# Conditional channel mixing, then a top-2 LoRA-expert linear layer with residual

A Trainium2 kernel in raw Bass, and a series of changes to it. Each change is traced through the code, then its result is given.

The prologue computes a small MLP and softmax from `cond`, forms the per-batch mixing matrices `agg` and bias rows, transposes `base_w` and the router, and splits these and the LoRA factors into `f32r` high and low parts. The main part runs 64 tiles of two batch rows each: TensorE mixes channels (`mix_chunk`), multiplies by the joint weight `w_hi`/`w_lo` (`main_chunk`) and applies the gated LoRA product (`up`). ScalarE makes the high parts, the exponentials and the stores, and VectorE makes the bias sums, the low parts, the top-2 routing and the final addition of `x`. `x_sb` and `mix_w` are rings of four slots, refilled by the sync queue after `out_ready` says that the slot's old tile is finished; before that, the bytes of `x_sb` serve as `mixk_raw`. All order between engines comes from counted semaphores.

## The reference

~~~python
import numpy as np
import jax
import jax.numpy as jnp
def _softmax(x, axis=-1):
    return jax.nn.softmax(x, axis=axis)
def _gelu(x):
    return jax.nn.gelu(x, approximate=True)
def _silu(x):
    return jax.nn.silu(x)
def _sigmoid(x):
    return jax.nn.sigmoid(x)
def _layernorm(x, axis=-1, eps=1e-05):
    m = jnp.mean(x, axis=axis, keepdims=True)
    v = jnp.var(x, axis=axis, keepdims=True)
    return (x - m) / jnp.sqrt(v + eps)
def _scatter_add(tgt, idx, src, axis=0):
    return tgt.at[idx].add(src)
def _segment_sum(src, seg, n):
    return jax.ops.segment_sum(src, seg, n)
kernel_name = 'mk_adaln_ffn_d1_seqx_r4_8b305b'
def setup_inputs(seed: int=0):
    np.random.seed(seed)
    _w = jnp.asarray
    def _rec_inputs():
        import jax
        import jax.numpy as jnp
        _rk = jax.random.key(seed)
        x = -0.000125 + 0.9999 * jax.random.normal(jax.random.fold_in(_rk, 1), (128, 64, 1024), jnp.float32)
        _lenS = 64 - jax.random.randint(jax.random.fold_in(_rk, 7), (128,), 0, max(1, 64 // 4) + 1, jnp.int32)
        _lenS2 = 64 - jax.random.randint(jax.random.fold_in(_rk, 8), (128,), 0, max(1, 64 // 4) + 1, jnp.int32)
        cond_128 = 0.0061147 + 1.02565 * jax.random.normal(jax.random.fold_in(_rk, 11), (128, 128), jnp.float32)
        return (x, cond_128)
    x, cond_128 = _rec_inputs()
    def _L0_cond_setup():
        import jax, jax.numpy as jnp
        import numpy as np
        K = 8
        T = 1.0
        D_EMBD = 128
        IN_C = 64
        OUT_C = 64
        BS = 32
        H = 1024
        HID = 128
        key = jax.random.key(seed)
        ks = jax.random.split(key, 10)
        s = lambda fan_in: 1.0 / np.sqrt(fan_in)
        return {'x': jax.random.normal(ks[0], (BS, IN_C, H), dtype=jnp.float32), 'embedding': jax.random.normal(ks[1], (BS, D_EMBD), dtype=jnp.float32), 'W0': jax.random.normal(ks[2], (D_EMBD, HID), dtype=jnp.float32) * s(D_EMBD), 'b0': jnp.zeros((HID,), dtype=jnp.float32), 'W1': jax.random.normal(ks[3], (HID, HID), dtype=jnp.float32) * s(HID), 'b1': jnp.zeros((HID,), dtype=jnp.float32), 'W2': jax.random.normal(ks[4], (HID, K), dtype=jnp.float32) * s(HID), 'b2': jnp.zeros((K,), dtype=jnp.float32), 'weight': jax.random.normal(ks[5], (K, OUT_C, IN_C, 1), dtype=jnp.float32) * s(IN_C), 'bias_k': jax.random.normal(ks[6], (K, OUT_C), dtype=jnp.float32) * 0.1}
    _L0_cond_all = _L0_cond_setup()
    _L0_cond_in = {k: v for k, v in _L0_cond_all.items() if k in ('W0', 'b0', 'W1', 'b1', 'W2', 'b2', 'weight', 'bias_k')}
    del _L0_cond_all
    def _L0_ffn_setup():
        import jax, jax.numpy as jnp
        import numpy as np
        R = 16
        ALPHA = 32
        SCALING = ALPHA / R
        E = 8
        TOP_K = 2
        key = jax.random.key(seed)
        ks = jax.random.split(key, 5)
        B, S, D = (4, 512, 1024)
        x = jax.random.normal(ks[0], (B, S, D), dtype=jnp.float32)
        base_W = jax.random.normal(ks[1], (D, D), dtype=jnp.float32) * 0.02
        router_W = jax.random.normal(ks[2], (E, D), dtype=jnp.float32) * 0.02
        lora_A = jax.random.normal(ks[3], (E, D, R), dtype=jnp.float32) * 0.02
        lora_B = jax.random.normal(ks[4], (E, R, D), dtype=jnp.float32) * 0.02
        return {'x': x, 'base_W': base_W, 'router_W': router_W, 'lora_A': lora_A, 'lora_B': lora_B}
    _L0_ffn_all = _L0_ffn_setup()
    _L0_ffn_in = {k: v for k, v in _L0_ffn_all.items() if k in ('base_W', 'router_W', 'lora_A', 'lora_B')}
    del _L0_ffn_all
    return {'x': x, 'cond_128': cond_128, 'L0_cond_W0': _L0_cond_in['W0'], 'L0_cond_b0': _L0_cond_in['b0'], 'L0_cond_W1': _L0_cond_in['W1'], 'L0_cond_b1': _L0_cond_in['b1'], 'L0_cond_W2': _L0_cond_in['W2'], 'L0_cond_b2': _L0_cond_in['b2'], 'L0_cond_weight': _L0_cond_in['weight'], 'L0_cond_bias_k': _L0_cond_in['bias_k'], 'L0_ffn_base_W': _L0_ffn_in['base_W'], 'L0_ffn_router_W': _L0_ffn_in['router_W'], 'L0_ffn_lora_A': _L0_ffn_in['lora_A'], 'L0_ffn_lora_B': _L0_ffn_in['lora_B']}
def reference(x, cond_128, L0_cond_W0, L0_cond_b0, L0_cond_W1, L0_cond_b1, L0_cond_W2, L0_cond_b2, L0_cond_weight, L0_cond_bias_k, L0_ffn_base_W, L0_ffn_router_W, L0_ffn_lora_A, L0_ffn_lora_B):
    import jax
    import jax.numpy as jnp
    def _L0_cond_ref(x, embedding, W0, b0, W1, b1, W2, b2, weight, bias_k):
        import jax, jax.numpy as jnp
        import numpy as np
        K = 8
        T = 1.0
        D_EMBD = 128
        IN_C = 64
        OUT_C = 64
        BS = 32
        H = 1024
        HID = 128
        h = jax.nn.gelu(embedding @ W0 + b0, approximate=False)
        h = jax.nn.gelu(h @ W1 + b1, approximate=False)
        att = jax.nn.softmax((h @ W2 + b2) / T, axis=-1)
        agg_w = jnp.einsum('bk,koi->boi', att, weight[..., 0])
        agg_b = att @ bias_k
        out = jnp.einsum('boi,bih->boh', agg_w, x) + agg_b[:, :, None]
        return out
    def _L0_ffn_ref(x, base_W, router_W, lora_A, lora_B):
        import jax, jax.numpy as jnp
        import numpy as np
        R = 16
        ALPHA = 32
        SCALING = ALPHA / R
        E = 8
        TOP_K = 2
        base = jnp.einsum('bsd,od->bso', x, base_W)
        logits = jnp.einsum('bsd,ed->bse', x, router_W)
        probs = jax.nn.softmax(logits.astype(jnp.float32), axis=-1)
        top_vals, top_idx = jax.lax.top_k(probs, TOP_K)
        rw = top_vals / jnp.sum(top_vals, axis=-1, keepdims=True)
        w_dense = jnp.sum(jax.nn.one_hot(top_idx, E, dtype=rw.dtype) * rw[..., None], axis=-2).astype(x.dtype)
        mid = jnp.einsum('bsd,edr->bser', x, lora_A)
        mid = mid * w_dense[..., None]
        inc = jnp.einsum('bser,erd->bsd', mid, lora_B)
        return base + inc * SCALING
    x = x + _L0_ffn_ref(_L0_cond_ref(x, cond_128, L0_cond_W0, L0_cond_b0, L0_cond_W1, L0_cond_b1, L0_cond_W2, L0_cond_b2, L0_cond_weight, L0_cond_bias_k), L0_ffn_base_W, L0_ffn_router_W, L0_ffn_lora_A, L0_ffn_lora_B)
    return x
_drawn_inputs = setup_inputs
def setup_inputs(seed=0):
    import zlib
    import numpy as np
    out = dict(_drawn_inputs(seed))
    spreads = {'L0_cond_b0': (0.0, 0.789), 'L0_cond_b1': (0.0, 0.468), 'L0_cond_b2': (0.0, 0.448)}
    factors = {}
    for name, (base, spread) in spreads.items():
        noise = np.random.default_rng([zlib.crc32(name.encode()), seed]).standard_normal(out[name].shape)
        drawn = base * np.exp(spread * noise) if base else spread * noise
        out[name] = jnp.asarray(drawn.astype(out[name].dtype))
    for name, factor in factors.items():
        out[name] = (out[name] * factor).astype(out[name].dtype)
    return out
~~~

## The kernel

This version passes the check below.

~~~python
import concourse.bass as bass
from concourse import mybir
from contextlib import ExitStack
def adaln_ffn_kernel(nc, x, cond, w0, b0, w1, b1, w2, b2, weight, bias_k, base_w, router_w, lora_a, lora_b, out):
    f32, f32r = mybir.dt.float32, mybir.dt.float32r
    ALU, ACT, AX = mybir.AluOpType, mybir.ActivationFunctionType, mybir.AxisListType
    B, C, D = x.shape
    P = 128
    PAR = P // C
    NT = B // PAR
    NC = D // P
    K = weight.shape[0]
    E, _, R = lora_a.shape
    ER = E * R
    NW = D + ER + E
    GW = -(-NW // 3 // 4) * 4
    GROUPS = [(0, GW), (GW, 2 * GW), (2 * GW, NW)]
    SIDE = D - 2 * GW
    SCALING = 32 / 16
    BANK = 512
    HALF = NC // 2
    XR = 4
    TOP = 2
    OG = BANK // B
    NA = C // PAR // OG
    Q = 32
    W_AFTER_AGG = {2: 2, 4: 3, 6: 4}
    W_LATE = 2 + len(W_AFTER_AGG)
    MK = 4
    x_t = x.rearrange("(t b) c d -> t (b c) d", b=PAR)
    out_t = out.rearrange("(t b) c d -> t (b c) d", b=PAR)
    bias_dram = nc.dram_tensor("bias_rows", [NT, PAR * C], f32)
    ctx = ExitStack()
    with ctx:
        def sb(name, shape, dt=f32):
            return ctx.enter_context(nc.sbuf_tensor(name, shape, dt))
        def sem(name):
            return ctx.enter_context(nc.semaphore(name))
        w_hi = sb("w_hi", [P, NC, NW], f32r)
        w_lo = sb("w_lo", [P, NC, NW], f32r)
        lb_hi = sb("lb_hi", [ER, D], f32r)
        lb_lo = sb("lb_lo", [ER, D], f32r)
        agg = sb("agg", [P, NT, C])
        x_sb = sb("x_sb", [P, XR, D])
        bias_sb = sb("bias_sb", [P, XR, P])
        mix_w = sb("mix_w", [P, XR, P])
        y_sum = sb("y_sum", [P, 2, BANK])
        y_hi = sb("y_hi", [P, 2, D], f32r)
        y_lo = sb("y_lo", [P, 2, D], f32r)
        out_sb = sb("out_sb", [P, 2, D])
        logits = sb("logits", [P, E])
        neg_max = sb("neg_max", [P, 1])
        beats = sb("beats", [P, E, 2 * E])
        ties = sb("ties", [P, E, E])
        earlier = sb("earlier", [P, E, E])
        rank = sb("rank", [P, E])
        chosen = sb("chosen", [P, E])
        exps = sb("exps", [P, E])
        picked = sb("picked", [P, E])
        total = sb("total", [P, 1])
        inv_total = sb("inv_total", [P, 1])
        gate = sb("gate", [P, E])
        mid = sb("mid", [P, ER])
        mid_hi = sb("mid_hi", [ER, P], f32r)
        mid_lo = sb("mid_lo", [ER, P], f32r)
        w_stage = sb("w_stage", [P, D // P, D])
        la_raw = sb("la_raw", [P, NC, E, R])
        lb_raw = out_sb[:, 0, :]
        rw_raw = out_sb[0:E, 1, :]
        mixk_raw = x_sb[:, :, :].rearrange("p s d -> p (s d)")
        mixk = sb("mixk", [P, C * C], f32r)
        att_rep = sb("att_rep", [P, P])
        att_parts = sb("att_parts", [P, B], f32r)
        ident = sb("ident", [P, P])
        warm = sb("warm", [P, 1])
        cond_sb = sb("cond_sb", [P, P])
        cond_t = sb("cond_t", [P, P])
        w0_sb, w1_sb = sb("w0_sb", [P, P]), sb("w1_sb", [P, P])
        w2_sb = sb("w2_sb", [P, K])
        b0_sb, b1_sb = sb("b0_sb", [P, 1]), sb("b1_sb", [P, 1])
        b2_sb = sb("b2_sb", [P, K])
        h1, h2 = sb("h1", [P, P]), sb("h2", [P, P])
        att = sb("att", [P, K])
        att_nm = sb("att_nm", [P, 1])
        att_sum = sb("att_sum", [P, 1])
        att_t = sb("att_t", [K, B])
        bk_sb = sb("bk_sb", [K, C])
        bias_rows = sb("bias_rows_sb", [B, C])
        acc = [[ctx.enter_context(nc.psum_tensor(f"acc{s}{h}", [P, BANK], f32)) for h in range(3)] for s in range(2)]
        y_ps = [ctx.enter_context(nc.psum_tensor(f"y_ps{h}", [P, BANK], f32)) for h in range(2)]
        side = [acc[s][2] for s in range(2)]
        MID = slice(SIDE, SIDE + ER)
        mid_ps = y_ps[1][:, 0:P]
        cond_in, mlp_in, mix_in, bk_in, rw_in, la_in, lb_in = (sem(n) for n in (
            "cond_in", "mlp_in", "mix_in", "bk_in", "rw_in", "la_in", "lb_in"))
        w_in = [sem(f"w_in{s}") for s in range(D // P)]
        zeros_set, consts_set = sem("zeros_set"), sem("consts_set")
        cond_on_pe, cond_t_ready = sem("cond_on_pe"), sem("cond_t_ready")
        mlp_mm, mlp_act, att_step, att_exp = sem("mlp_mm"), sem("mlp_act"), sem("att_step"), sem("att_exp")
        att_tr, att_t_ready, bias_mm, bias_ready, bias_out = (sem(n) for n in (
            "att_tr", "att_t_ready", "bias_mm", "bias_ready", "bias_out"))
        w_tr, w_hi_set, w_lo_set = sem("w_tr"), sem("w_hi_set"), sem("w_lo_set")
        rw_tr, rw_hi_set, rw_lo_set = sem("rw_tr"), sem("rw_hi_set"), sem("rw_lo_set")
        la_hi_set, la_lo_set, lb_hi_set, lb_lo_set = (sem(n) for n in (
            "la_hi_set", "la_lo_set", "lb_hi_set", "lb_lo_set"))
        mixk_zero, mixk_hi_set, mixk_set, att_hi_set, att_lo_set = (sem(n) for n in (
            "mixk_zero", "mixk_hi_set", "mixk_set", "att_hi_set", "att_lo_set"))
        agg_mm, agg_taken = sem("agg_mm"), sem("agg_taken")
        x_in = [sem(f"x_in{s}") for s in range(XR)]
        mix_w_in = [sem(f"mix_w_in{s}") for s in range(XR)]
        MIX_W = 16 * (PAR + 1)
        mixed, y_sum_ready, y_hi_ready, y_lo_ready = (sem(n) for n in (
            "mixed", "y_sum_ready", "y_hi_ready", "y_lo_ready"))
        main_done, route_step, exps_ready, mid_tr, mid_hi_ready, mid_lo_ready = (sem(n) for n in (
            "main_done", "route_step", "exps_ready", "mid_tr", "mid_hi_ready", "mid_lo_ready"))
        up_done, out_ready = sem("up_done"), sem("out_ready")
        out_stored = [sem(f"out_stored{s}") for s in range(2)]
        ROUTE = 12
        def from_tile(t, n):
            return t >= n if isinstance(t, int) else True
        def before_tile(t, n):
            return t < n if isinstance(t, int) else True
        def over_tiles(eng, body):
            for t in range(XR):
                body(t, t)
            with eng.Fori(1, NT // XR - 1) as i:
                for k in range(XR):
                    body(i * XR + k, k)
            for t in range(NT - XR, NT):
                body(t, t % XR)
        block = ctx.enter_context(nc.Block())
        @block.sync
        def _(sp):
            sp.dma_start(cond_sb[:, :], cond).then_inc(cond_in, 16)
            sp.dma_start(w0_sb[:, :], w0).then_inc(mlp_in, 16)
            sp.dma_start(b0_sb[:, :], b0.rearrange("(p a) -> p a", a=1)).then_inc(mlp_in, 16)
            sp.dma_start(w1_sb[:, :], w1).then_inc(mlp_in, 16)
            sp.dma_start(b1_sb[:, :], b1.rearrange("(p a) -> p a", a=1)).then_inc(mlp_in, 16)
            sp.dma_start(w2_sb[:, :], w2).then_inc(mlp_in, 16)
            sp.dma_start(b2_sb[:, :], b2.partition_broadcast(P)).then_inc(mlp_in, 16)
            sp.dma_start(bk_sb[:, :], bias_k).then_inc(bk_in, 16)
            for g in range(D // P):
                sp.dma_start(w_stage[:, g, :], base_w[g * P:(g + 1) * P, :]).then_inc(w_in[g], 16)
            def mixing_weights(t, k):
                for b in range(PAR):
                    part = slice(b * C, (b + 1) * C)
                    sp.dma_start(mix_w[part, k, part], agg[part, t, :]).then_inc(mix_w_in[k], 16)
                sp.dma_start(bias_sb[:, k, :], bias_dram[t, :].partition_broadcast(P)).then_inc(mix_w_in[k], 16)
            def load(t, k):
                sp.wait_ge(out_ready, 3 * (t - XR) + 3)
                sp.dma_start(x_sb[:, k, :], x_t[t, :, :]).then_inc(x_in[k], 16)
                mixing_weights(t, k)
            sp.wait_ge(mixk_set, MK)
            for k in range(XR):
                sp.dma_start(x_sb[:, k, :], x_t[k, :, :]).then_inc(x_in[k], 16)
            sp.wait_ge(bias_ready, 1)
            sp.dma_start(bias_dram.rearrange("t (b c) -> (t b) c", b=PAR), bias_rows[:, :]).then_inc(bias_out, 16)
            sp.wait_ge(bias_out, 16)
            sp.wait_ge(agg_taken, PAR * PAR * NA)
            sp.wait_ge(zeros_set, 4)
            for k in range(XR):
                mixing_weights(k, k)
            with sp.Fori(1, NT // XR) as i:
                for k in range(XR):
                    load(i * XR + k, k)
        @block.gpsimd
        def _(pool):
            nc.gpsimd.memset(ident[:, :], 0.0).then_inc(zeros_set, 1)
            nc.gpsimd.memset(earlier[:, :, :], 1.0).then_inc(zeros_set, 1)
            pool.wait_ge(zeros_set, 2)
            nc.gpsimd.affine_select(out=ident[:, :], in_=ident[:, :], compare_op=ALU.not_equal, fill=1.0,
                                    base=0, pattern=[[-1, P]], channel_multiplier=1).then_inc(consts_set, 1)
            nc.gpsimd.affine_select(out=earlier[:, :, :], in_=earlier[:, :, :], compare_op=ALU.is_gt, fill=0.0,
                                    base=0, pattern=[[1, E], [-1, E]], channel_multiplier=0).then_inc(consts_set, 1)
            nc.gpsimd.memset(mixk_raw[:, C * C // 2:], 0.0).then_inc(mixk_zero, 1)
            nc.gpsimd.memset(att_rep[:, :], 0.0).then_inc(zeros_set, 1)
            nc.gpsimd.memset(mix_w[:, :, :], 0.0).then_inc(zeros_set, 1)
            pool.dma_start(rw_raw[:, :], router_w).then_inc(rw_in, 16)
            for c in range(NC):
                pool.dma_start(la_raw[:, c, :, :],
                               lora_a[:, c * P:(c + 1) * P, :].rearrange("e p r -> p e r")).then_inc(la_in, 16)
            pool.dma_start(lb_raw[:, :], lora_b.rearrange("e r d -> (e r) d")).then_inc(lb_in, 16)
            pool.wait_ge(la_in, 16 * NC)
            la_v = la_raw[:, :, :, :].rearrange("p c e r -> p c (e r)")
            nc.gpsimd.tensor_copy(w_hi[:, :, D:D + ER], la_v).then_inc(la_hi_set, 1)
            pool.wait_ge(la_hi_set, 1)
            nc.gpsimd.tensor_tensor(w_lo[:, :, D:D + ER], la_v, w_hi[:, :, D:D + ER].bitcast(f32),
                                    ALU.subtract).then_inc(la_lo_set, 1)
            pool.wait_ge(lb_in, 16)
            nc.gpsimd.tensor_copy(lb_hi[:, :], lb_raw[:, :]).then_inc(lb_hi_set, 1)
            pool.wait_ge(lb_hi_set, 1)
            nc.gpsimd.tensor_tensor(lb_lo[:, :], lb_raw[:, :], lb_hi[:, :].bitcast(f32),
                                    ALU.subtract).then_inc(lb_lo_set, 1)
        @block.tensor
        def _(pe):
            def transpose_w(g):
                pe.wait_ge(w_in[g], 16)
                for h in range(2):
                    if g >= 2:
                        pe.wait_ge(w_lo_set, 2 * (g - 2) + h + 1)
                    for j in range(HALF):
                        c = h * HALF + j
                        last = nc.tensor.transpose(acc[g % 2][h][:, j * P:(j + 1) * P],
                                                   w_stage[:, g, c * P:(c + 1) * P], ident[:, :])
                    last.then_inc(w_tr, 1)
            def mixing_kernels(n):
                pe.wait_ge(mixk_set, n * MK // NA + 1)
                if n >= 2:
                    pe.wait_ge(agg_taken, PAR * PAR * (n - 1))
                for j in range(OG):
                    o = (OG * n + j) * PAR * C
                    last = nc.tensor.matmul(y_ps[n % 2][:, j * B:(j + 1) * B], mixk[:, o:o + PAR * C],
                                            att_parts[:, :], start=True, stop=True)
                last.then_inc(agg_mm, 1)
            pe.wait_ge(consts_set, 2)
            pe.wait_ge(cond_in, 16)
            nc.tensor.transpose(side[0][:, 0:P], cond_sb[:, :], ident[:, :]).then_inc(cond_on_pe, 1)
            pe.wait_ge(cond_t_ready, 1)
            pe.wait_ge(mlp_in, 16 * 6)
            nc.tensor.matmul(side[1][:, 0:P], w0_sb[:, :], cond_t[:, :], start=True, stop=True).then_inc(mlp_mm, 1)
            pe.wait_ge(mlp_act, 1)
            nc.tensor.matmul(side[0][:, 0:P], w1_sb[:, :], h1[:, :], start=True, stop=True).then_inc(mlp_mm, 1)
            pe.wait_ge(mlp_act, 2)
            nc.tensor.matmul(side[1][:, 0:K], h2[:, :], w2_sb[:, :], start=True, stop=True).then_inc(mlp_mm, 1)
            transpose_w(0)
            pe.wait_ge(att_step, 4)
            nc.tensor.transpose(side[0][:, 0:B], att_rep[:, :], ident[:, :]).then_inc(att_tr, 1)
            transpose_w(1)
            pe.wait_ge(bk_in, 16)
            pe.wait_ge(att_t_ready, 1)
            pe.wait_ge(att_lo_set, 2)
            nc.tensor.matmul(side[0][:, 0:C], att_t[:, :], bk_sb[:, :], start=True, stop=True).then_inc(bias_mm, 1)
            for n in range(NA):
                mixing_kernels(n)
                if n in W_AFTER_AGG:
                    transpose_w(W_AFTER_AGG[n])
            for g in range(W_LATE, D // P - 1):
                transpose_w(g)
            pe.wait_ge(rw_in, 16)
            for c in range(NC):
                last = nc.tensor.transpose(side[1][:, c * E:(c + 1) * E], rw_raw[:, c * P:(c + 1) * P],
                                           ident[0:E, 0:E])
            last.then_inc(rw_tr, 1)
            def mix_chunk(t, k, c):
                h, j = c // HALF, c % HALF
                if c == 0:
                    pe.wait_ge(x_in[k], (t - k) * (16 // XR) + 16)
                    pe.wait_ge(mix_w_in[k], (t - k) * (MIX_W // XR) + MIX_W)
                if j == 0:
                    if isinstance(t, int) and t == 0:
                        pe.wait_ge(agg_taken, PAR * PAR * NA)
                    else:
                        pe.wait_ge(y_sum_ready, 2 * (t - 1) + h + 1)
                    if h == 1 and from_tile(t, 2):
                        pe.wait_ge(mid_hi_ready, t - 1)
                        pe.wait_ge(mid_lo_ready, t - 1)
                last = nc.tensor.matmul(y_ps[h][:, j * P:(j + 1) * P], x_sb[:, k, c * P:(c + 1) * P], mix_w[:, k, :],
                                        start=True, stop=True)
                if j == HALF - 1:
                    last.then_inc(mixed, 1)
            def main_chunk(t, k, c):
                if c % HALF == 0:
                    pe.wait_ge(y_hi_ready, 2 * t + c // HALF + 1)
                    pe.wait_ge(y_lo_ready, 2 * t + c // HALF + 1)
                if c == 0 and from_tile(t, 2):
                    pe.wait_ge(out_ready, 3 * (t - 2) + 3)
                last = main_products(k, c, range(3))
                if c == NC - 1:
                    last.then_inc(main_done, 1)
            def main_products(k, c, groups):
                s = k % 2
                for y, w, first, final in ((y_hi, w_hi, True, False), (y_hi, w_lo, False, False),
                                           (y_lo, w_hi, False, True)):
                    for g in groups:
                        a, z = GROUPS[g]
                        last = nc.tensor.matmul(acc[s][g][:, 0:z - a], y[:, s, c * P:(c + 1) * P], w[:, c, a:z],
                                                start=(c == 0 and first), stop=(c == NC - 1 and final))
                return last
            def transpose_mid(t, k):
                pe.wait_ge(route_step, ROUTE * t + ROUTE)
                pe.wait_ge(y_sum_ready, 2 * min(t + 1, NT - 1) + 2 if isinstance(t, int) else 2 * t + 4)
                nc.tensor.transpose(mid_ps, mid[:, :], ident[:, :]).then_inc(mid_tr, 1)
            def up(t, k):
                pe.wait_ge(mid_hi_ready, t + 1)
                pe.wait_ge(mid_lo_ready, t + 1)
                for g in range(3):
                    up_group(k, g)
            def up_group(k, g):
                a, z = GROUPS[g][0], min(GROUPS[g][1], D)
                for m, w, final in ((mid_hi, lb_hi, False), (mid_hi, lb_lo, False), (mid_lo, lb_hi, True)):
                    last = nc.tensor.matmul(acc[k % 2][g][:, 0:z - a], m[:, :], w[:, a:z], start=False, stop=final,
                                            skip_group_check=True)
                last.then_inc(up_done, 1)
            for c in range(NC):
                mix_chunk(0, 0, c)
            transpose_w(D // P - 1)
            pe.wait_ge(w_hi_set, 2 * NC)
            pe.wait_ge(w_lo_set, 2 * NC)
            pe.wait_ge(rw_hi_set, 1)
            pe.wait_ge(rw_lo_set, 1)
            pe.wait_ge(la_lo_set, 1)
            pe.wait_ge(lb_lo_set, 1)
            def tile(t, k):
                if isinstance(t, int) and t == NT - 1:
                    return last_tile(t, k)
                for c in range(NC):
                    main_chunk(t, k, c)
                    mix_chunk(t + 1, (k + 1) % XR, c)
                    if c == 2 and from_tile(t, 1):
                        transpose_mid(t - 1, (k - 1) % XR)
                    if c == 4 and from_tile(t, 1):
                        up(t - 1, (k - 1) % XR)
            def last_tile(t, k):
                pe.wait_ge(out_ready, 3 * (t - 2) + 3)
                for g in (2, 1, 0):
                    for c in range(NC):
                        if g == 2 and c % HALF == 0:
                            pe.wait_ge(y_hi_ready, 2 * t + c // HALF + 1)
                            pe.wait_ge(y_lo_ready, 2 * t + c // HALF + 1)
                        last = main_products(k, c, (g,))
                        if g == 2 and c == NC - 1:
                            last.then_inc(main_done, 1)
                            transpose_mid(t - 1, (k - 1) % XR)
                        if g == 1 and c == HALF:
                            up(t - 1, (k - 1) % XR)
                        if g == 0 and c == HALF:
                            transpose_mid(t, k)
                    if g == 0:
                        pe.wait_ge(mid_hi_ready, t + 1)
                        pe.wait_ge(mid_lo_ready, t + 1)
                        for u in (2, 1, 0):
                            up_group(k, u)
            over_tiles(pe, tile)
        @block.scalar
        def _(act):
            nc.scalar.activation(warm[:, :], nc.const_aps.tensor(0.0, (P, 1)), ACT.Gelu)
            act.wait_ge(mixk_zero, 2)
            for q in range(P // Q):
                act.dma_start(mixk_raw[q * Q:q * Q + K, :],
                              weight.rearrange("k o i a -> k (o i a)")).then_inc(mix_in, 16)
            def take_w(g):
                for h in range(2):
                    act.wait_ge(w_tr, 2 * g + h + 1)
                    nc.scalar.activation(w_hi[:, h * HALF:(h + 1) * HALF, g * P:(g + 1) * P],
                                         acc[g % 2][h][:, :].rearrange("p (c n) -> p c n", c=HALF),
                                         ACT.Copy).then_inc(w_hi_set, 1)
            act.wait_ge(mlp_mm, 1)
            nc.scalar.activation(h1[:, :], side[1][:, 0:P], ACT.Gelu, bias=b0_sb[:, :]).then_inc(mlp_act, 1)
            act.wait_ge(mlp_mm, 2)
            nc.scalar.activation(h2[:, :], side[0][:, 0:P], ACT.Gelu, bias=b1_sb[:, :]).then_inc(mlp_act, 1)
            nc.scalar.activation(warm[:, :], nc.const_aps.tensor(0.0, (P, 1)), ACT.Exp)
            act.wait_ge(att_step, 2)
            nc.scalar.activation(exps[:, :], att[:, :], ACT.Exp, bias=att_nm[:, :],
                                 accum_out=att_sum[:, :]).then_inc(att_exp, 1)
            take_w(0)
            act.wait_ge(att_tr, 1)
            nc.scalar.activation(att_parts[:, :], side[0][:, 0:B], ACT.Copy).then_inc(att_hi_set, 1)
            take_w(1)
            def take_agg(n):
                act.wait_ge(agg_mm, n + 1)
                for o in range(PAR):
                    for b in range(PAR):
                        src = y_ps[n % 2][o * C:(o + 1) * C, :].rearrange("i (j t b) -> i b t j", j=OG, b=PAR)
                        dst = agg[b * C:(b + 1) * C, :, :].rearrange("i t (n j o) -> i n o t j", j=OG, o=PAR)
                        nc.scalar.copy(dst[:, n, o, :, :], src[:, b, :, :]).then_inc(agg_taken, 1)
            for n in range(NA):
                take_agg(n)
                if n in W_AFTER_AGG:
                    take_w(W_AFTER_AGG[n])
            for g in range(W_LATE, D // P - 1):
                take_w(g)
            act.wait_ge(rw_tr, 1)
            nc.scalar.activation(w_hi[:, :, D + ER:NW], side[1][:, 0:NC * E].rearrange("p (c e) -> p c e", c=NC),
                                 ACT.Copy).then_inc(rw_hi_set, 1)
            take_w(D // P - 1)
            def split_y(t, k, h):
                act.wait_ge(y_sum_ready, 2 * t + h + 1)
                if from_tile(t, 2):
                    act.wait_ge(main_done, t - 1)
                nc.scalar.activation(y_hi[:, k % 2, h * BANK:(h + 1) * BANK], y_sum[:, h, :],
                                     ACT.Copy).then_inc(y_hi_ready, 1)
            def exponents(t, k):
                act.wait_ge(route_step, ROUTE * t + 2)
                nc.scalar.activation(exps[:, :], logits[:, :], ACT.Exp, bias=neg_max[:, :]).then_inc(exps_ready, 1)
            def split_mid(t, k):
                act.wait_ge(mid_tr, t + 1)
                if from_tile(t, 1):
                    act.wait_ge(up_done, 3 * t)
                nc.scalar.activation(mid_hi[:, :], mid_ps, ACT.Copy).then_inc(mid_hi_ready, 1)
            split_y(0, 0, 0)
            def tile(t, k):
                if from_tile(t, 1):
                    exponents(t - 1, (k - 1) % XR)
                split_y(t, k, 1)
                if from_tile(t, 1):
                    split_mid(t - 1, (k - 1) % XR)
                if before_tile(t, NT - 1):
                    split_y(t + 1, (k + 1) % XR, 0)
                if isinstance(t, int) and t == NT - 1:
                    exponents(t, k)
                if from_tile(t, 1):
                    store(t - 1, (k - 1) % XR)
            def store(t, k):
                act.wait_ge(out_ready, 3 * t + 3)
                act.dma_start(out_t[t, :, :], out_sb[:, k % 2, :]).then_inc(out_stored[k % 2], 16)
            over_tiles(act, tile)
            split_mid(NT - 1, (NT - 1) % XR)
            for n, g in enumerate((2, 1, 0)):
                a, z = GROUPS[g][0], min(GROUPS[g][1], D)
                act.wait_ge(out_ready, 3 * (NT - 1) + n + 1)
                act.dma_start(out_t[NT - 1, :, a:z], out_sb[:, (NT - 1) % 2, a:z]).then_inc(out_stored[1], 16)
            act.wait_ge(out_stored[0], 16 * (NT // 2))
            act.wait_ge(out_stored[1], 16 * (NT // 2 - 1 + 3))
        @block.vector
        def _(dve):
            def take_w(g):
                for h in range(2):
                    dve.wait_ge(w_hi_set, 2 * g + h + 1)
                    w = (slice(None), slice(h * HALF, (h + 1) * HALF), slice(g * P, (g + 1) * P))
                    nc.vector.tensor_tensor(w_lo[w], acc[g % 2][h][:, :].rearrange("p (c n) -> p c n", c=HALF),
                                            w_hi[w].bitcast(f32), ALU.subtract).then_inc(w_lo_set, 1)
            nc.vector.memset(mixk_raw[:, :C * C // 2], 0.0).then_inc(mixk_zero, 1)
            dve.wait_ge(cond_on_pe, 1)
            nc.vector.tensor_copy(cond_t[:, :], side[0][:, 0:P]).then_inc(cond_t_ready, 1)
            dve.wait_ge(mlp_mm, 3)
            nc.vector.tensor_tensor(att[:, :], side[1][:, 0:K], b2_sb[:, :], ALU.add).then_inc(att_step, 1)
            dve.wait_ge(att_step, 1)
            nc.vector.tensor_reduce(att_nm[:, :], att[:, :], AX.X, ALU.max, negate=True).then_inc(att_step, 1)
            dve.wait_ge(att_exp, 1)
            nc.vector.reciprocal(att_sum[:, :], att_sum[:, :]).then_inc(att_step, 1)
            dve.wait_ge(att_step, 3)
            dve.wait_ge(zeros_set, 3)
            nc.vector.tensor_scalar(att_rep[:, :].rearrange("b (q k) -> b q k", k=Q)[:, :, 0:K],
                                    exps[:, :].unsqueeze(1).broadcast_to([B, P // Q, K]), att_sum[:, :], None,
                                    ALU.mult).then_inc(att_step, 1)
            def split_mixk(m):
                cols = slice(m * C * C // MK, (m + 1) * C * C // MK)
                nc.vector.tensor_copy(mixk[:, cols], mixk_raw[:, cols]).then_inc(mixk_hi_set, 1)
                dve.wait_ge(mixk_hi_set, m + 1)
                nc.vector.tensor_tensor(mixk[2 * Q:, cols], mixk_raw[2 * Q:, cols], mixk[2 * Q:, cols].bitcast(f32),
                                        ALU.subtract).then_inc(mixk_set, 1)
            dve.wait_ge(mix_in, 16 * P // Q)
            split_mixk(0)
            dve.wait_ge(att_hi_set, 1)
            nc.vector.tensor_copy(att_t[:, :], side[0][0:K, 0:B]).then_inc(att_t_ready, 1)
            for q in (1, 3):
                rows = slice(q * Q, (q + 1) * Q)
                nc.vector.tensor_tensor(att_parts[rows, :], side[0][rows, 0:B], att_parts[rows, :].bitcast(f32),
                                        ALU.subtract).then_inc(att_lo_set, 1)
            take_w(0)
            dve.wait_ge(bias_mm, 1)
            nc.vector.tensor_copy(bias_rows[:, :], side[0][:, 0:C]).then_inc(bias_ready, 1)
            split_mixk(1)
            take_w(1)
            split_mixk(2)
            take_w(2)
            split_mixk(3)
            for g in range(3, D // P - 1):
                take_w(g)
            dve.wait_ge(rw_hi_set, 1)
            rw = (slice(None), slice(None), slice(D + ER, NW))
            nc.vector.tensor_tensor(w_lo[rw], side[1][:, 0:NC * E].rearrange("p (c e) -> p c e", c=NC),
                                    w_hi[rw].bitcast(f32), ALU.subtract).then_inc(rw_lo_set, 1)
            take_w(D // P - 1)
            def add_bias(t, k, h):
                if h == 0:
                    dve.wait_ge(mix_w_in[k], (t - k) * (MIX_W // XR) + MIX_W)
                dve.wait_ge(mixed, 2 * t + h + 1)
                nc.vector.tensor_tensor(y_sum[:, h, :].rearrange("p (c r) -> p c r", c=HALF),
                                        y_ps[h][:, :].rearrange("p (c r) -> p c r", c=HALF),
                                        bias_sb[:, k, :].unsqueeze(1).broadcast_to([P, HALF, P]),
                                        ALU.add).then_inc(y_sum_ready, 1)
            def split_y(t, k, h):
                dve.wait_ge(y_hi_ready, 2 * t + h + 1)
                cols = slice(h * BANK, (h + 1) * BANK)
                nc.vector.tensor_tensor(y_lo[:, k % 2, cols], y_sum[:, h, :], y_hi[:, k % 2, cols].bitcast(f32),
                                        ALU.subtract).then_inc(y_lo_ready, 1)
            def route_logits(t, k):
                dve.wait_ge(main_done, t + 1)
                nc.vector.tensor_copy(logits[:, :], side[k % 2][:, SIDE + ER:SIDE + ER + E]).then_inc(route_step, 1)
                dve.wait_ge(route_step, ROUTE * t + 1)
                nc.vector.tensor_reduce(neg_max[:, :], logits[:, :], AX.X, ALU.max, negate=True).then_inc(route_step, 1)
            def route_choice(t, k):
                other = logits[:, :].unsqueeze(1).broadcast_to([P, E, E])
                own = logits[:, :].unsqueeze(2).broadcast_to([P, E, E])
                nc.vector.tensor_tensor(beats[:, :, 0:E], other, own, ALU.is_gt).then_inc(route_step, 1)
                nc.vector.tensor_tensor(ties[:, :, :], other, own, ALU.is_equal).then_inc(route_step, 1)
                dve.wait_ge(route_step, ROUTE * t + 4)
                nc.vector.tensor_tensor(beats[:, :, E:2 * E], ties[:, :, :], earlier[:, :, :],
                                        ALU.mult).then_inc(route_step, 1)
                dve.wait_ge(route_step, ROUTE * t + 5)
                nc.vector.tensor_reduce(rank[:, :], beats[:, :, :], AX.X, ALU.add).then_inc(route_step, 1)
                dve.wait_ge(route_step, ROUTE * t + 6)
                nc.vector.tensor_scalar(chosen[:, :], rank[:, :], float(TOP), None, ALU.is_lt).then_inc(route_step, 1)
            def route_weigh(t, k):
                dve.wait_ge(route_step, ROUTE * t + 7)
                dve.wait_ge(exps_ready, t + 1)
                nc.vector.tensor_tensor(picked[:, :], exps[:, :], chosen[:, :], ALU.mult).then_inc(route_step, 1)
                dve.wait_ge(route_step, ROUTE * t + 8)
                nc.vector.tensor_reduce(total[:, :], picked[:, :], AX.X, ALU.add).then_inc(route_step, 1)
                dve.wait_ge(route_step, ROUTE * t + 9)
                nc.vector.reciprocal(inv_total[:, :], total[:, :]).then_inc(route_step, 1)
                dve.wait_ge(route_step, ROUTE * t + 10)
                nc.vector.tensor_scalar(gate[:, :], picked[:, :], inv_total[:, :], SCALING,
                                        ALU.mult, ALU.mult).then_inc(route_step, 1)
                dve.wait_ge(route_step, ROUTE * t + 11)
                if from_tile(t, 1):
                    dve.wait_ge(mid_tr, t)
                nc.vector.tensor_tensor(mid[:, :].rearrange("p (e r) -> p e r", e=E),
                                        side[k % 2][:, MID].rearrange("p (e r) -> p e r", e=E),
                                        gate[:, :].unsqueeze(2).broadcast_to([P, E, R]),
                                        ALU.mult).then_inc(route_step, 1)
            def split_mid(t, k):
                dve.wait_ge(mid_hi_ready, t + 1)
                nc.vector.tensor_tensor(mid_lo[:, :], mid_ps, mid_hi[:, :].bitcast(f32),
                                        ALU.subtract).then_inc(mid_lo_ready, 1)
            def add_x(t, k, groups=(0, 1, 2)):
                if from_tile(t, 2):
                    dve.wait_ge(out_stored[k % 2], 8 * (t - k % 2))
                for n, g in enumerate(groups):
                    a, z = GROUPS[g][0], min(GROUPS[g][1], D)
                    dve.wait_ge(up_done, 3 * t + n + 1)
                    nc.vector.tensor_tensor(out_sb[:, k % 2, a:z], acc[k % 2][g][:, 0:z - a], x_sb[:, k, a:z],
                                            ALU.add).then_inc(out_ready, 1)
            add_bias(0, 0, 0)
            split_y(0, 0, 0)
            def tile(t, k):
                if from_tile(t, 1):
                    route_logits(t - 1, (k - 1) % XR)
                add_bias(t, k, 1)
                if from_tile(t, 1):
                    route_choice(t - 1, (k - 1) % XR)
                    route_weigh(t - 1, (k - 1) % XR)
                split_y(t, k, 1)
                if from_tile(t, 1):
                    split_mid(t - 1, (k - 1) % XR)
                if before_tile(t, NT - 1):
                    add_bias(t + 1, (k + 1) % XR, 0)
                    split_y(t + 1, (k + 1) % XR, 0)
                if isinstance(t, int) and t == NT - 1:
                    route_logits(t, k)
                    route_choice(t, k)
                    route_weigh(t, k)
                if from_tile(t, 1):
                    add_x(t - 1, (k - 1) % XR)
            over_tiles(dve, tile)
            last = (NT - 1, (NT - 1) % XR)
            split_mid(*last)
            add_x(*last, groups=(2, 1, 0))
    return nc
_INS = ['x', 'cond_128', 'L0_cond_W0', 'L0_cond_b0', 'L0_cond_W1', 'L0_cond_b1', 'L0_cond_W2', 'L0_cond_b2',
        'L0_cond_weight', 'L0_cond_bias_k', 'L0_ffn_base_W', 'L0_ffn_router_W', 'L0_ffn_lora_A', 'L0_ffn_lora_B']
def kernel(**inputs):
    import numpy as np
    import concourse.bacc as bacc
    from concourse.bass_utils import run_bass_kernel_spmd
    nc = bacc.Bacc("TRN2", target_bir_lowering=False, num_devices=1)
    arrays, args = {}, []
    for name in _INS:
        a = np.ascontiguousarray(inputs[name])
        arrays[f"in_{name}"] = a
        args.append(nc.dram_tensor(f"in_{name}", a.shape, mybir.dt.from_np(a.dtype), kind="ExternalInput").ap())
    shape = inputs['x'].shape
    args.append(nc.dram_tensor("out", shape, mybir.dt.float32, kind="ExternalOutput").ap())
    adaln_ffn_kernel(nc, *args)
    r = run_bass_kernel_spmd(nc, [arrays], core_ids=[0])
    return r.results[0]["out"]
~~~

## The check

Each version is built for the chip and then run in the instruction-level simulator with its race detector on. The run must end, and the outputs must be finite and agree with the reference within bounds. A version can fail by a data race (a PSUM bank conflict among them), a semaphore race, a deadlock, NaN or inf, wrong values, a read of memory that it has not written, or a refusal by the build. The simulator fills memory that was never written with NaN and refuses most reads of bytes that still belong to an earlier tile.

## Change 1, to the kernel above

~~~diff
--- before.py
+++ after.py
@@ -151,8 +151,7 @@
                 sp.dma_start(x_sb[:, k, :], x_t[t, :, :]).then_inc(x_in[k], 16)
                 mixing_weights(t, k)
             sp.wait_ge(mixk_set, MK)
-            for k in range(XR):
-                sp.dma_start(x_sb[:, k, :], x_t[k, :, :]).then_inc(x_in[k], 16)
+            sp.dma_start(x_sb[:, 0, :], x_t[0, :, :]).then_inc(x_in[0], 16)
             sp.wait_ge(bias_ready, 1)
             sp.dma_start(bias_dram.rearrange("t (b c) -> (t b) c", b=PAR), bias_rows[:, :]).then_inc(bias_out, 16)
             sp.wait_ge(bias_out, 16)
~~~

The prologue after the `mixk_set` wait now loads only slot 0 of `x_sb` in place of all `XR` slots. Two things are to be checked: whether each of `x_in[1]` to `x_in[3]` can reach the 16 that `mix_chunk` awaits for tiles 1 to 3, and whether slots 1 to 3 hold those tiles when `mix_chunk` and `add_x` read them.

The only prologue load of a tile into `x_sb` is now `sp.dma_start(x_sb[:, 0, :], x_t[0, :, :]).then_inc(x_in[0], 16)`; the later `for k in range(XR):` calls just `mixing_weights(k, k)`. The next line that adds to `x_in[1]` is inside `load(5, 1)`, behind `load(4, 0)`, which waits for `out_ready` at 3. TensorE in `tile(0, 0)` runs `main_chunk(0, 0, 0)` and then `mix_chunk(1, 1, 0)`, which awaits `x_in[1]` at 0 * 4 + 16 = 16 while it holds 0. The first three increments of `out_ready` come from `add_x(0, 0)`, which needs `up_done`, and TensorE calls `up(0, 0)` only in tile 1.

So SP waits for VectorE, VectorE for TensorE, and TensorE for SP. `mixed` stays at 2, which holds `add_bias(1, 1, 0)`; `y_sum_ready` stays at 2, which holds ScalarE's `split_y(1, 1, 0)`.

Slots 1 to 3 still hold `mixk_raw`, the flattened view of `x_sb`. That is a second fault, but the wait in `mix_chunk` stands before the read and halts TensorE first.

Verdict: it deadlocks.

Result: the version deadlocked.

~~~text
DeadlockException: Deadlock detected!
simulate(): machine quiescent with 19 timeline(s) still parked — deadlock:
  core 0 I-1870: parked on SemWait { wait: SyncWait { sync_type: semaphore, id: 154, ant_name: Some("y_sum_ready"), wait_mode: sem_ge_imm, wait_value: Some(3), wait_reg: None }, receive_overhead_ns: 8 }
  core 0 I-1872: parked on DeviceAcquire { device: Engine { engine: Activation, component: WAIT_STAGE }, role: OTHER, parts: DeviceParts { mask: 65535, mode: 0 } }
  core 0 I-1874: parked on DeviceAcquire { device: Engine { engine: Activation, component: WAIT_STAGE }, role: OTHER, parts: DeviceParts { mask: 65535, mode: 0 } }
  core 0 I-1876: parked on DeviceAcquire { device: Engine { engine: Activation, component: WAIT_STAGE }, role: OTHER, parts: DeviceParts { mask: 65535, mode: 0 } }
[cut]
~~~

## Change 2, to the kernel above

~~~diff
--- before.py
+++ after.py
@@ -91,8 +91,9 @@
         side = [acc[s][2] for s in range(2)]
         MID = slice(SIDE, SIDE + ER)
         mid_ps = y_ps[1][:, 0:P]
-        cond_in, mlp_in, mix_in, bk_in, rw_in, la_in, lb_in = (sem(n) for n in (
-            "cond_in", "mlp_in", "mix_in", "bk_in", "rw_in", "la_in", "lb_in"))
+        cond_in, mix_in, bk_in, rw_in, la_in, lb_in = (sem(n) for n in (
+            "cond_in", "mix_in", "bk_in", "rw_in", "la_in", "lb_in"))
+        mlp_in = [sem(f"mlp_in{n}") for n in range(3)]
         w_in = [sem(f"w_in{s}") for s in range(D // P)]
         zeros_set, consts_set = sem("zeros_set"), sem("consts_set")
         cond_on_pe, cond_t_ready = sem("cond_on_pe"), sem("cond_t_ready")
@@ -132,12 +133,12 @@
         @block.sync
         def _(sp):
             sp.dma_start(cond_sb[:, :], cond).then_inc(cond_in, 16)
-            sp.dma_start(w0_sb[:, :], w0).then_inc(mlp_in, 16)
-            sp.dma_start(b0_sb[:, :], b0.rearrange("(p a) -> p a", a=1)).then_inc(mlp_in, 16)
-            sp.dma_start(w1_sb[:, :], w1).then_inc(mlp_in, 16)
-            sp.dma_start(b1_sb[:, :], b1.rearrange("(p a) -> p a", a=1)).then_inc(mlp_in, 16)
-            sp.dma_start(w2_sb[:, :], w2).then_inc(mlp_in, 16)
-            sp.dma_start(b2_sb[:, :], b2.partition_broadcast(P)).then_inc(mlp_in, 16)
+            sp.dma_start(w0_sb[:, :], w0).then_inc(mlp_in[0], 16)
+            sp.dma_start(b0_sb[:, :], b0.rearrange("(p a) -> p a", a=1)).then_inc(mlp_in[0], 16)
+            sp.dma_start(w1_sb[:, :], w1).then_inc(mlp_in[1], 16)
+            sp.dma_start(b1_sb[:, :], b1.rearrange("(p a) -> p a", a=1)).then_inc(mlp_in[1], 16)
+            sp.dma_start(w2_sb[:, :], w2).then_inc(mlp_in[2], 16)
+            sp.dma_start(b2_sb[:, :], b2.partition_broadcast(P)).then_inc(mlp_in[2], 16)
             sp.dma_start(bk_sb[:, :], bias_k).then_inc(bk_in, 16)
             for g in range(D // P):
                 sp.dma_start(w_stage[:, g, :], base_w[g * P:(g + 1) * P, :]).then_inc(w_in[g], 16)
@@ -151,14 +152,15 @@
                 sp.dma_start(x_sb[:, k, :], x_t[t, :, :]).then_inc(x_in[k], 16)
                 mixing_weights(t, k)
             sp.wait_ge(mixk_set, MK)
-            for k in range(XR):
-                sp.dma_start(x_sb[:, k, :], x_t[k, :, :]).then_inc(x_in[k], 16)
+            sp.dma_start(x_sb[:, 0, :], x_t[0, :, :]).then_inc(x_in[0], 16)
             sp.wait_ge(bias_ready, 1)
             sp.dma_start(bias_dram.rearrange("t (b c) -> (t b) c", b=PAR), bias_rows[:, :]).then_inc(bias_out, 16)
             sp.wait_ge(bias_out, 16)
             sp.wait_ge(agg_taken, PAR * PAR * NA)
             sp.wait_ge(zeros_set, 4)
-            for k in range(XR):
+            mixing_weights(0, 0)
+            for k in range(1, XR):
+                sp.dma_start(x_sb[:, k, :], x_t[k, :, :]).then_inc(x_in[k], 16)
                 mixing_weights(k, k)
             with sp.Fori(1, NT // XR) as i:
                 for k in range(XR):
@@ -216,11 +218,13 @@
             pe.wait_ge(cond_in, 16)
             nc.tensor.transpose(side[0][:, 0:P], cond_sb[:, :], ident[:, :]).then_inc(cond_on_pe, 1)
             pe.wait_ge(cond_t_ready, 1)
-            pe.wait_ge(mlp_in, 16 * 6)
+            pe.wait_ge(mlp_in[0], 32)
             nc.tensor.matmul(side[1][:, 0:P], w0_sb[:, :], cond_t[:, :], start=True, stop=True).then_inc(mlp_mm, 1)
             pe.wait_ge(mlp_act, 1)
+            pe.wait_ge(mlp_in[1], 32)
             nc.tensor.matmul(side[0][:, 0:P], w1_sb[:, :], h1[:, :], start=True, stop=True).then_inc(mlp_mm, 1)
             pe.wait_ge(mlp_act, 2)
+            pe.wait_ge(mlp_in[2], 32)
             nc.tensor.matmul(side[1][:, 0:K], h2[:, :], w2_sb[:, :], start=True, stop=True).then_inc(mlp_mm, 1)
             transpose_w(0)
             pe.wait_ge(att_step, 4)
~~~

`mlp_in` becomes three semaphores, one per layer, and the first loads of `x_sb` slots 1 to 3 move behind `mixing_weights(0, 0)`. Two things are to be checked: whether each use of `b0_sb`, `b1_sb` and `b2_sb` is ordered, through `mlp_mm`, behind the matching `mlp_in[n]` wait, and whether each `x_in[k]` counts exactly one load before `mix_chunk` first awaits it.

The loads of `w0_sb` and `b0_sb` add 16 each to `mlp_in[0]`; the pairs for layers 1 and 2 do the same to `mlp_in[1]` and `mlp_in[2]`. TensorE awaits 32, the full sum, before each of its three matmuls. ScalarE reads `b0_sb` after `act.wait_ge(mlp_mm, 1)` and `b1_sb` after `act.wait_ge(mlp_mm, 2)`; VectorE reads `b2_sb` after `dve.wait_ge(mlp_mm, 3)`. Each count is added by the matmul that follows the matching wait, so every bias has landed when it is read.

Slot 0 is loaded once after `mixk_set`, and slots 1 to 3 once in `for k in range(1, XR):`, so each `x_in[k]` gets 16. `mix_chunk` awaits (t - k) * 4 + 16: 16 for tiles 0 to 3, and 16 more per round, as `load` adds.

No wait ahead of that loop needs slots 1 to 3: `agg_taken` at 32 comes from matmuls on `mixk`, and `bias_out` from the bias store. VectorE's reads of `mixk_raw` in those bytes ended before `mixk_set` reached 4.

Verdict: it passes the check.

Result: the version passed the check.

## Change 3, on top of change 2

~~~diff
--- before.py
+++ after.py
@@ -142,6 +142,11 @@
             sp.dma_start(bk_sb[:, :], bias_k).then_inc(bk_in, 16)
             for g in range(D // P):
                 sp.dma_start(w_stage[:, g, :], base_w[g * P:(g + 1) * P, :]).then_inc(w_in[g], 16)
+            for c in range(NC):
+                sp.dma_start(la_raw[:, c, :, :],
+                             lora_a[:, c * P:(c + 1) * P, :].rearrange("e p r -> p e r")).then_inc(la_in, 16)
+            sp.dma_start(lb_raw[:, :], lora_b.rearrange("e r d -> (e r) d")).then_inc(lb_in, 16)
+            sp.dma_start(rw_raw[:, :], router_w).then_inc(rw_in, 16)
             def mixing_weights(t, k):
                 for b in range(PAR):
                     part = slice(b * C, (b + 1) * C)
@@ -177,19 +182,9 @@
             nc.gpsimd.memset(mixk_raw[:, C * C // 2:], 0.0).then_inc(mixk_zero, 1)
             nc.gpsimd.memset(att_rep[:, :], 0.0).then_inc(zeros_set, 1)
             nc.gpsimd.memset(mix_w[:, :, :], 0.0).then_inc(zeros_set, 1)
-            pool.dma_start(rw_raw[:, :], router_w).then_inc(rw_in, 16)
-            for c in range(NC):
-                pool.dma_start(la_raw[:, c, :, :],
-                               lora_a[:, c * P:(c + 1) * P, :].rearrange("e p r -> p e r")).then_inc(la_in, 16)
-            pool.dma_start(lb_raw[:, :], lora_b.rearrange("e r d -> (e r) d")).then_inc(lb_in, 16)
-            pool.wait_ge(la_in, 16 * NC)
-            la_v = la_raw[:, :, :, :].rearrange("p c e r -> p c (e r)")
-            nc.gpsimd.tensor_copy(w_hi[:, :, D:D + ER], la_v).then_inc(la_hi_set, 1)
             pool.wait_ge(la_hi_set, 1)
-            nc.gpsimd.tensor_tensor(w_lo[:, :, D:D + ER], la_v, w_hi[:, :, D:D + ER].bitcast(f32),
-                                    ALU.subtract).then_inc(la_lo_set, 1)
-            pool.wait_ge(lb_in, 16)
-            nc.gpsimd.tensor_copy(lb_hi[:, :], lb_raw[:, :]).then_inc(lb_hi_set, 1)
+            nc.gpsimd.tensor_tensor(w_lo[:, :, D:D + ER], la_raw[:, :, :, :].rearrange("p c e r -> p c (e r)"),
+                                    w_hi[:, :, D:D + ER].bitcast(f32), ALU.subtract).then_inc(la_lo_set, 1)
             pool.wait_ge(lb_hi_set, 1)
             nc.gpsimd.tensor_tensor(lb_lo[:, :], lb_raw[:, :], lb_hi[:, :].bitcast(f32),
                                     ALU.subtract).then_inc(lb_lo_set, 1)
@@ -371,12 +366,16 @@
                 take_agg(n)
                 if n in W_AFTER_AGG:
                     take_w(W_AFTER_AGG[n])
+            act.wait_ge(la_in, 16 * NC)
+            nc.scalar.activation(w_hi[:, :, D:D + ER], la_raw[:, :, :, :].rearrange("p c e r -> p c (e r)"),
+                                 ACT.Copy).then_inc(la_hi_set, 1)
+            act.wait_ge(lb_in, 16)
+            nc.scalar.activation(lb_hi[:, :], lb_raw[:, :], ACT.Copy).then_inc(lb_hi_set, 1)
             for g in range(W_LATE, D // P - 1):
                 take_w(g)
             act.wait_ge(rw_tr, 1)
             nc.scalar.activation(w_hi[:, :, D + ER:NW], side[1][:, 0:NC * E].rearrange("p (c e) -> p c e", c=NC),
                                  ACT.Copy).then_inc(rw_hi_set, 1)
-            take_w(D // P - 1)
             def split_y(t, k, h):
                 act.wait_ge(y_sum_ready, 2 * t + h + 1)
                 if from_tile(t, 2):
@@ -392,6 +391,7 @@
                     act.wait_ge(up_done, 3 * t)
                 nc.scalar.activation(mid_hi[:, :], mid_ps, ACT.Copy).then_inc(mid_hi_ready, 1)
             split_y(0, 0, 0)
+            take_w(D // P - 1)
             def tile(t, k):
                 if from_tile(t, 1):
                     exponents(t - 1, (k - 1) % XR)
@@ -465,7 +465,6 @@
             rw = (slice(None), slice(None), slice(D + ER, NW))
             nc.vector.tensor_tensor(w_lo[rw], side[1][:, 0:NC * E].rearrange("p (c e) -> p c e", c=NC),
                                     w_hi[rw].bitcast(f32), ALU.subtract).then_inc(rw_lo_set, 1)
-            take_w(D // P - 1)
             def add_bias(t, k, h):
                 if h == 0:
                     dve.wait_ge(mix_w_in[k], (t - k) * (MIX_W // XR) + MIX_W)
@@ -528,6 +527,7 @@
                                             ALU.add).then_inc(out_ready, 1)
             add_bias(0, 0, 0)
             split_y(0, 0, 0)
+            take_w(D // P - 1)
             def tile(t, k):
                 if from_tile(t, 1):
                     route_logits(t - 1, (k - 1) % XR)
~~~

The `lora_a`, `lora_b` and `router_w` loads move to the sync queue, the `w_hi` and `lb_hi` copies to ScalarE, and the last `take_w` behind `split_y(0, 0, 0)`. Two things are to be checked: whether Pool's reads of `la_raw` and `lb_raw` stay ordered behind `la_in` and `lb_in`, and whether `take_w` and `split_y` follow an order on ScalarE and VectorE that TensorE can satisfy.

SP's eight `lora_a` loads bring `la_in` to 128, and the `lora_b` load brings `lb_in` to 16. ScalarE awaits exactly these counts before the copies that set `la_hi_set` and `lb_hi_set`. Pool awaits each of those before the subtraction that reads `la_raw` or `lb_raw`, so both inputs have landed. `lb_raw` lies in `out_sb` slot 0; its first overwrite, in `add_x`, needs `up_done`, and TensorE passes `pe.wait_ge(lb_lo_set, 1)` before any `up`.

TensorE issues all eight `mix_chunk(0, 0, c)` and then `transpose_w(7)`. For tile 0 both halves await `agg_taken` at 32, not `y_sum_ready`, so `mixed` reaches 2 without any split. VectorE's `add_bias(0, 0, 0)` then sets `y_sum_ready` to 1, ScalarE's `split_y` sets `y_hi_ready`, and VectorE's `split_y` follows.

`transpose_w(7)` awaits `w_lo_set` at 11 and 12, which `take_w(5)` supplies earlier on VectorE. It brings `w_tr` to 16; the moved `take_w(7)` calls bring `w_hi_set` and then `w_lo_set` to 16. TensorE awaits both before its first `main_chunk`.

Verdict: it passes the check.

Result: the version passed the check.

## Change 4, on top of change 2

~~~diff
--- before.py
+++ after.py
@@ -152,7 +152,8 @@
                 sp.dma_start(x_sb[:, k, :], x_t[t, :, :]).then_inc(x_in[k], 16)
                 mixing_weights(t, k)
             sp.wait_ge(mixk_set, MK)
-            sp.dma_start(x_sb[:, 0, :], x_t[0, :, :]).then_inc(x_in[0], 16)
+            for k in range(XR):
+                sp.dma_start(x_sb[:, k, :], x_t[k, :, :]).then_inc(x_in[k], 16)
             sp.wait_ge(bias_ready, 1)
             sp.dma_start(bias_dram.rearrange("t (b c) -> (t b) c", b=PAR), bias_rows[:, :]).then_inc(bias_out, 16)
             sp.wait_ge(bias_out, 16)
~~~

The prologue after the `mixk_set` wait loads all `XR` slots of `x_sb`, and the later loop that loads slots 1 to 3 stays. Two things are to be checked: whether a given count of `x_in[k]` stands for the load that `mix_chunk` means to await, and whether every write of `x_sb` slots 1 to 3 is ordered against other writes and reads of those bytes.

`x_in[1]` to `x_in[3]` gain 16 from each prologue loop, so they reach 32 without any `load`. `mix_chunk` awaits (t - k) * 4 + 16: 16 for tile 1, but 32 for tile 5, which is met before `load(5, 1)` runs. This count alone does not name the load. The next line of `mix_chunk` awaits `mix_w_in[k]` at (t - k) * 12 + 48, and `mixing_weights` adds 48 once per tile, issued on the same queue after that tile's load. Its DMAs span 64 or 128 partitions, so each runs on all 16 engines. The Trainium skill's page "DMA: Bandwidth & Descriptors" states that an engine's semaphore increment lands only after every earlier write from that engine. A full `mix_w_in[k]` therefore proves the load.

By that rule SP's wait for `bias_out` at 16, on a 128-row store issued after the first loads, also proves those loads before the second ones start. The `mixk_raw` reads ended at `mixk_set` 4. `mix_chunk` reads follow `mix_w_in[k]`, `add_x` follows through `up_done`, and each `load` awaits the `out_ready` of the slot's previous tile.

Verdict: it passes the check.

Result: the version passed the check.

## Change 5, on top of change 2

~~~diff
--- before.py
+++ after.py
@@ -158,9 +158,7 @@
             sp.wait_ge(bias_out, 16)
             sp.wait_ge(agg_taken, PAR * PAR * NA)
             sp.wait_ge(zeros_set, 4)
-            mixing_weights(0, 0)
-            for k in range(1, XR):
-                sp.dma_start(x_sb[:, k, :], x_t[k, :, :]).then_inc(x_in[k], 16)
+            for k in range(XR):
                 mixing_weights(k, k)
             with sp.Fori(1, NT // XR) as i:
                 for k in range(XR):
~~~

The later prologue loop now calls only `mixing_weights(k, k)` for every slot and no longer loads `x_sb` slots 1 to 3. Two things are to be checked: whether `x_sb` slots 1 to 3 receive tiles 1 to 3 before `mix_chunk` reads them, and whether `load`, which waits on `out_ready`, can proceed given what `mix_chunk` awaits on `x_in[k]`.

Directly after the `mixk_set` wait, the version it starts from loads slot 0 alone, and the changed loop issues only the `mix_w` and `bias_sb` DMAs of `mixing_weights(k, k)`. No line outside `load` writes a tile into slots 1 to 3, and `load` begins at tile 4. Tiles 1 to 3 are thus never fetched: the slots keep the `mixk_raw` bytes, and `x_in[1]` to `x_in[3]` stay at 0.

`load(4, 0)` awaits `out_ready` at 3 * 0 + 3 = 3, and `load(5, 1)`, the first to add to `x_in[1]`, queues behind it. Those three increments are `add_x(0, 0)`, which needs `up_done`; TensorE reaches `up(0, 0)` only in tile 1. But in `tile(0, 0)`, straight after `main_chunk(0, 0, 0)`, `mix_chunk(1, 1, 0)` awaits `x_in[1]` at 16. TensorE waits for SP, SP for VectorE, and VectorE for TensorE.

Tile 0's two halves leave `mixed` and `y_sum_ready` at 2. VectorE stands in `add_bias(1, 1, 0)` and ScalarE in `split_y(1, 1, 0)`, each needing a third. The wrong slot contents are not read, because TensorE's wait precedes the matmul.

Verdict: it deadlocks.

Result: the version deadlocked.

~~~text
DeadlockException: Deadlock detected!
simulate(): machine quiescent with 19 timeline(s) still parked — deadlock:
  core 0 I-1872: parked on SemWait { wait: SyncWait { sync_type: semaphore, id: 156, ant_name: Some("y_sum_ready"), wait_mode: sem_ge_imm, wait_value: Some(3), wait_reg: None }, receive_overhead_ns: 8 }
  core 0 I-1874: parked on DeviceAcquire { device: Engine { engine: Activation, component: WAIT_STAGE }, role: OTHER, parts: DeviceParts { mask: 65535, mode: 0 } }
  core 0 I-1876: parked on DeviceAcquire { device: Engine { engine: Activation, component: WAIT_STAGE }, role: OTHER, parts: DeviceParts { mask: 65535, mode: 0 } }
  core 0 I-1878: parked on DeviceAcquire { device: Engine { engine: Activation, component: WAIT_STAGE }, role: OTHER, parts: DeviceParts { mask: 65535, mode: 0 } }
[cut]
~~~

## Change 6, to the kernel above

~~~diff
--- before.py
+++ after.py
@@ -158,7 +158,9 @@
             sp.wait_ge(bias_out, 16)
             sp.wait_ge(agg_taken, PAR * PAR * NA)
             sp.wait_ge(zeros_set, 4)
-            for k in range(XR):
+            mixing_weights(0, 0)
+            for k in range(1, XR):
+                sp.dma_start(x_sb[:, k, :], x_t[k, :, :]).then_inc(x_in[k], 16)
                 mixing_weights(k, k)
             with sp.Fori(1, NT // XR) as i:
                 for k in range(XR):
~~~

The second prologue loop now also loads `x_sb` slots 1 to 3 before their `mixing_weights`, and the earlier loop over all `XR` slots stays. Two things are to be checked: whether all writes of `x_sb` slots 1 to 3 are ordered against one another and against reads in `mix_chunk` and `add_x`, and whether `x_in[k]` advances by 16 per tile, as `mix_chunk` counts.

Slots 1 to 3 are written twice before the `Fori`. Between the two rounds SP issues the 128-row `bias_rows` store and awaits `bias_out` at 16. That store and the 128-partition loads each use all 16 engines, and the Trainium skill's page "DMA: Bandwidth & Descriptors" says that an engine's semaphore increment lands only after that engine's earlier writes. So the first round has landed before the second starts, and the `mixk_raw` reads ended at `mixk_set` 4. The second round precedes `mixing_weights(k, k)` on the queue; by the same rule `mix_w_in[k]` at 48 proves it. `mix_chunk` awaits that 48 before reading the slot, and `add_x` follows through `up_done`. Each later `load` first awaits `out_ready` for the slot's previous tile.

`x_in[k]` for slots 1 to 3 reaches 32 in the prologue, while `mix_chunk` awaits 16 and then 16 more per round, so that wait runs one load early. `mix_w_in[k]` is exact: `mixing_weights` adds `MIX_W` = 48 once per tile, after the tile's load, and `mix_chunk` awaits (t - k) * 12 + 48. Its 64- and 128-partition DMAs cover all 16 engines, so every tile is present.

Verdict: it passes the check.

Result: the version passed the check.
